# First full version of a fused two-layer graph network with residual layer norms: on-chip edge sorting, run sums, and software-pipelined node loops on all five engines

A Trainium2 kernel in raw Bass, reviewed for correctness before it was run.

## The reference

~~~python
import numpy as np
import jax
import jax.numpy as jnp
def _softmax(x, axis=-1):
    return jax.nn.softmax(x, axis=axis)
def _gelu(x):
    return jax.nn.gelu(x, approximate=True)
def _silu(x):
    return jax.nn.silu(x)
def _sigmoid(x):
    return jax.nn.sigmoid(x)
def _layernorm(x, axis=-1, eps=1e-05):
    m = jnp.mean(x, axis=axis, keepdims=True)
    v = jnp.var(x, axis=axis, keepdims=True)
    return (x - m) / jnp.sqrt(v + eps)
def _scatter_add(tgt, idx, src, axis=0):
    return tgt.at[idx].add(src)
def _segment_sum(src, seg, n):
    return jax.ops.segment_sum(src, seg, n)
kernel_name = 'mk_gnn_resnorm_d2_gnn_r64_fb11b2'
def setup_inputs(seed: int=0):
    np.random.seed(seed)
    _w = jnp.asarray
    def _rec_inputs():
        import jax
        import jax.numpy as jnp
        _gk = jax.random.key(seed)
        x = -8.776e-05 + 1 * jax.random.normal(jax.random.fold_in(_gk, 1), (10000, 512), jnp.float32)
        src = jax.random.randint(jax.random.fold_in(_gk, 2), (2500,), 0, 10000, jnp.int32)
        dst = jnp.minimum((10000 * jax.random.uniform(jax.random.fold_in(_gk, 3), (2500,)) ** 2.0).astype(jnp.int32), 9999)
        _o = jnp.argsort(dst, stable=True)
        src = src[_o]
        dst = dst[_o]
        edge_weight = jax.random.uniform(jax.random.fold_in(_gk, 12), (2500,), jnp.float32, 0.0, 0.999996)
        return (x, src, dst, edge_weight)
    x, src, dst, edge_weight = _rec_inputs()
    def _L0_gnn_setup():
        import jax, jax.numpy as jnp
        import numpy as np
        N = 10000
        E = 2500
        D_IN = 512
        D_OUT = 512
        key = jax.random.key(seed)
        k1, k2, k3, k4, k5 = jax.random.split(key, 5)
        x = jax.random.normal(k1, (N, D_IN), dtype=jnp.float32)
        edge_index = jax.random.randint(k2, (2, E), 0, N, dtype=jnp.int64)
        edge_attr = jax.random.uniform(k3, (E,), dtype=jnp.float32)
        W = jax.random.normal(k4, (D_IN, D_OUT), dtype=jnp.float32) * 0.05
        b = jax.random.normal(k5, (D_OUT,), dtype=jnp.float32) * 0.05
        return {'x': x, 'edge_index': edge_index, 'edge_attr': edge_attr, 'W': W, 'b': b}
    _L0_gnn_all = _L0_gnn_setup()
    _L0_gnn_in = {k: v for k, v in _L0_gnn_all.items() if k in ('W', 'b')}
    del _L0_gnn_all
    def _L1_gnn_setup():
        import jax, jax.numpy as jnp
        import numpy as np
        N = 50000
        E = 6250
        D_IN = 512
        D_HID = 32
        D_OUT = 512
        key = jax.random.key(seed)
        k1, k2, k3, k4 = jax.random.split(key, 4)
        x = jax.random.normal(k1, (N, D_IN), dtype=jnp.float32)
        edge_index = jax.random.randint(k2, (2, E), 0, N, dtype=jnp.int64)
        W1 = jax.random.normal(k3, (D_IN, D_HID), dtype=jnp.float32) * (1.0 / np.sqrt(D_IN))
        b1 = jnp.zeros((D_HID,), dtype=jnp.float32)
        W2 = jax.random.normal(k4, (D_HID, D_OUT), dtype=jnp.float32) * (1.0 / np.sqrt(D_HID))
        b2 = jnp.zeros((D_OUT,), dtype=jnp.float32)
        return {'x': x, 'edge_index': edge_index, 'W1': W1, 'b1': b1, 'W2': W2, 'b2': b2}
    _L1_gnn_all = _L1_gnn_setup()
    _L1_gnn_in = {k: v for k, v in _L1_gnn_all.items() if k in ('W1', 'b1', 'W2', 'b2')}
    del _L1_gnn_all
    return {'x': x, 'src': src, 'dst': dst, 'edge_weight': edge_weight, 'L0_gnn_W': _L0_gnn_in['W'], 'L0_gnn_b': _L0_gnn_in['b'], 'L1_gnn_W1': _L1_gnn_in['W1'], 'L1_gnn_b1': _L1_gnn_in['b1'], 'L1_gnn_W2': _L1_gnn_in['W2'], 'L1_gnn_b2': _L1_gnn_in['b2']}
def reference(x, src, dst, edge_weight, L0_gnn_W, L0_gnn_b, L1_gnn_W1, L1_gnn_b1, L1_gnn_W2, L1_gnn_b2):
    import jax
    import jax.numpy as jnp
    def _L0_gnn_ref(x, edge_index, edge_attr, W, b):
        import jax, jax.numpy as jnp
        import numpy as np
        N = 10000
        E = 2500
        D_IN = 512
        D_OUT = 512
        n = x.shape[0]
        row, col = (edge_index[0], edge_index[1])
        loop = jnp.arange(n, dtype=edge_index.dtype)
        row_f = jnp.concatenate([row, loop])
        col_f = jnp.concatenate([col, loop])
        ew = jnp.concatenate([edge_attr, jnp.ones((n,), dtype=edge_attr.dtype)])
        deg = jax.ops.segment_sum(ew, col_f, num_segments=n)
        dinv = jnp.where(deg > 0, jax.lax.rsqrt(deg), 0.0)
        norm = dinv[row_f] * ew * dinv[col_f]
        h = x @ W
        msg = h[row_f] * norm[:, None]
        out = jax.ops.segment_sum(msg, col_f, num_segments=n)
        return out + b
    def _L1_gnn_ref(x, edge_index, W1, b1, W2, b2):
        import jax, jax.numpy as jnp
        import numpy as np
        N = 50000
        E = 6250
        D_IN = 512
        D_HID = 32
        D_OUT = 512
        h = jax.nn.relu(x @ W1 + b1) @ W2 + b2
        row, col = (edge_index[0], edge_index[1])
        agg = jax.ops.segment_sum(h[col], row, num_segments=h.shape[0])
        return h + agg
    edge_index = jnp.stack([src, dst])
    x = _layernorm(x + _L0_gnn_ref(x, edge_index, edge_weight, L0_gnn_W, L0_gnn_b), axis=-1)
    x = _layernorm(x + _L1_gnn_ref(x, edge_index, L1_gnn_W1, L1_gnn_b1, L1_gnn_W2, L1_gnn_b2), axis=-1)
    return x
_drawn_inputs = setup_inputs
def setup_inputs(seed=0):
    import zlib
    import numpy as np
    out = dict(_drawn_inputs(seed))
    spreads = {'L1_gnn_b1': (0.0, 0.1), 'L1_gnn_b2': (0.0, 0.1)}
    factors = {}
    for name, (base, spread) in spreads.items():
        noise = np.random.default_rng([zlib.crc32(name.encode()), seed]).standard_normal(out[name].shape)
        drawn = base * np.exp(spread * noise) if base else spread * noise
        out[name] = jnp.asarray(drawn.astype(out[name].dtype))
    for name, factor in factors.items():
        out[name] = (out[name] * factor).astype(out[name].dtype)
    return out
~~~

## The kernel

A first version; none has passed the check yet.

The kernel runs both graph layers and both layer norms in one launch. It ranks the edges by key with comparison counts on TensorE and permutes them by one-hot matmuls. It sums each run of equal keys per 128-edge tile and gathers the sums back by node with indirect DMAs. Normalised rows stay resident in the large `Y` buffer between the layers, and the setup scratch lives in the part of `Y` that is filled last. Products use a high/low float32r split to keep fp32 accuracy, and each engine runs a hand-pipelined loop ordered by semaphores.

~~~python
from contextlib import ExitStack
import concourse.bass as bass
from concourse import mybir
F32 = mybir.dt.float32
F32R = mybir.dt.float32r
BF16 = mybir.dt.bfloat16
I32 = mybir.dt.int32
I16 = mybir.dt.int16
ALU = mybir.AluOpType
ACT = mybir.ActivationFunctionType
P = 128
EPS = 1e-5
SMALLEST_DEGREE = 1e-30
NO_ROW = 8192.0
def before(q, k, n, m):
    return q + (k - n) // m, (k - n) % m
def wait(eng, sem, value):
    if not isinstance(value, int) or value > 0:
        eng.wait_ge(sem, value)
def steps(eng, total, head, tail, m, step):
    assert head % m == 0
    rounds = (total - head - tail) // m
    for s in range(head):
        step(s // m, s % m)
    with eng.Fori(0, rounds) as r:
        for k in range(m):
            step(r + head // m, k)
    for s in range(head + rounds * m, total):
        step(s // m, s % m)
def graph_layers(nc, x, src, dst, ew, w, b, w1, b1, w2, b2, out):
    N, D = x.shape
    E = src.shape[0]
    H = w1.shape[1]
    KC = D // P
    NT = -(-N // P)
    TAIL = N - (NT - 1) * P
    ET = -(-E // P)
    EP = E // ET
    assert EP * ET == E and EP <= P and D == KC * P
    K2 = H + 1
    S3 = 3 * K2
    sums0 = nc.dram_tensor("edge_sums_0", (ET * P, D), F32).ap()
    sums1 = nc.dram_tensor("edge_sums_1", (ET * P, H), F32).ap()
    hidden = nc.dram_tensor("hidden", (N, H), F32).ap()
    with ExitStack() as ctx:
        def sb(name, shape, dt=F32):
            return ctx.enter_context(nc.sbuf_tensor(name, shape, dt))
        def sem(name):
            return ctx.enter_context(nc.semaphore(name))
        def sems(name, n):
            return [sem(f"{name}{i}") for i in range(n)]
        Y = sb("Y", [P, NT * D])
        taken = [12 * D]
        def scratch(words):
            at = taken[0]
            taken[0] += words
            assert taken[0] <= NT * D
            return Y[:, at:at + words]
        iota_col = scratch(P)
        iota_part = sb("iota_part", [P, 1])
        ident = sb("ident", [P, P])
        below = scratch(P)
        last_row = sb("last_row", [P, 1])
        ones = scratch(P)
        one = sb("one", [1, 1])
        eps = sb("eps", [P, 1])
        bias = sb("bias", [P, D])
        w_hi = sb("w_hi", [P, KC, D], F32R)
        w_lo = sb("w_lo", [P, KC, D], F32R)
        w1_sb = sb("w1_sb", [P, KC, H])
        b1_sb = sb("b1_sb", [1, H])
        dinv = sb("dinv", [P, NT])
        run_end = sb("run_end", [P, 2, NT], I32)
        fan = sb("fan", [P, NT])
        edge = sb("edge", [P, 2, 3, ET])
        edge_row = sb("edge_row", [P, 2, ET], I32)
        coef = scratch(ET)
        x_t = sb("x_t", [P, 2, D])
        z_t = sb("z_t", [P, 2, D])
        zT_hi = sb("zT_hi", [P, 2, KC, P], F32R)
        zT_lo = sb("zT_lo", [P, 2, KC, P], F32R)
        xb_t = sb("xb_t", [P, 2, D])
        y_t = sb("y_t", [P, 2, D])
        yT = sb("yT", [P, 2, KC, P])
        r_t = sb("r_t", [P, 2, H])
        end_idx = sb("end_idx", [P, 4], I32)
        stats = sb("stats", [P, 4, 6])
        mv = sb("mv", [P, 4, 2])
        sd = sb("sd", [P, 4])
        rstd = sb("rstd", [P, 4])
        shift = sb("shift", [P, 4])
        psum = ctx.enter_context(nc.psum_tensor("psum", [P, 8, 512], F32))
        key_col_i = scratch(2 * ET).bitcast(I32)[0:EP, :].rearrange("p (g t) -> p g t", g=2)
        ew_col = scratch(ET)[0:EP, :]
        cols = scratch(2 * ET)[0:EP, :].rearrange("p (g t) -> p g t", g=2)
        key_row_i = scratch(2 * E).bitcast(I32).rearrange("p (g e) -> p g e", g=2)
        twice = scratch(ET)[0:EP, :]
        row_keys = scratch(E // 2).bitcast(I16)
        greater = scratch(E).bitcast(BF16).rearrange("p (s e) -> p s e", s=2)
        tied = scratch(P).bitcast(BF16).rearrange("p (s e) -> p s e", s=2)
        ones16 = scratch(1).bitcast(BF16)
        zeros16 = scratch(P // 2).bitcast(BF16)
        ints = scratch(2 * ET).bitcast(I32).rearrange("p (s t) -> p s t", s=2)
        parts = scratch(2 * ET).rearrange("p (s t) -> p s t", s=2)
        hot_lo = scratch(ET * P).rearrange("p (t c) -> p t c", t=ET)
        hot_hi = scratch(ET * ET).rearrange("p (t c) -> p t c", t=ET)
        placed = scratch(3 * ET * ET).rearrange("p (t v c) -> p t v c", t=ET, v=3)
        node_hi = scratch(2 * ET * NT).rearrange("p (t v c) -> p t v c", t=ET, v=2)
        count_ = scratch(3 * NT).rearrange("p (s c) -> p s c", s=3)
        flat = scratch(2 * NT).rearrange("p (s c) -> p s c", s=2)
        lookup = scratch(2 * P).rearrange("p (s c) -> p s c", s=2)
        found = scratch(NT)
        src_inv = scratch(ET)
        gathered = scratch(ET * D).rearrange("p (t c) -> p t c", t=ET)
        w_f = scratch(KC * D).rearrange("p (c n) -> p c n", c=KC)
        same = xb_t[:, :, 0:P]
        open_run = xb_t[:, :, P:2 * P]
        sum_t = y_t
        prev_key = sb("prev_key", [P, 2])
        M2 = 4
        v_t = [x_t[:, 0, :], x_t[:, 1, :], xb_t[:, 0, :], xb_t[:, 1, :]]
        small = z_t[:, 0, :].rearrange("p (s c) -> p s c", s=M2)
        hid_t = small[:, :, 0:H]
        agg_t = small[:, :, H:2 * H]
        sum33 = z_t[:, 1, 0:M2 * K2].rearrange("p (s c) -> p s c", s=M2)
        w2_parts = w_hi[0:S3, 0, :]
        w2_f = x_t[0:S3, 0, :]
        w2_h = w_lo[0:S3, 1, :]
        w2_l = x_t[0:S3, 1, :]
        is_mid = y_t[0:S3, 0, D - 2:D]
        split = yT[:, 0, :, 0:S3]
        splitT = zT_hi[0:S3, 1, :, :]
        spare = (yT[:, 1, :, :].rearrange("p c n -> p (c n)"), z_t[:, 1, D // 2:D])
        def gathered1(t):
            per = D // H
            return spare[t // per][:, t % per * H:(t % per + 1) * H]
        edges_in = sem("edges_in")
        rows_in = sem("rows_in")
        weights_in = sem("weights_in")
        small_in = sem("small_in")
        w2_in = sem("w2_in")
        iotas_done = sem("iotas_done")
        dve_seq = sem("dve_seq")
        dve_consts = sem("dve_consts")
        row_key_down = sem("row_key_down")
        compared = sem("compared")
        counted = sem("counted")
        ranks_taken = sem("ranks_taken")
        placed_ready = sem("placed_ready")
        permuted = sem("permuted")
        hist_ready = sem("hist_ready")
        hist_done = sem("hist_done")
        prefix_ready = sem("prefix_ready")
        prefix_done = sem("prefix_done")
        degree_ready = sem("degree_ready")
        degree_root = sem("degree_root")
        dinv_ready = sem("dinv_ready")
        lo_row = sem("lo_row")
        lo_hot = sem("lo_hot")
        looked_up = sem("looked_up")
        look_taken = sem("look_taken")
        edges_sorted = sem("edges_sorted")
        coef_ready = sem("coef_ready")
        edge_rows_in = [sems("edge_rows_in", ET), sems("edge_hid_in", ET)]
        key_row = sem("key_row")
        same_ready = sem("same_ready")
        tile_summed = sem("tile_summed")
        sum_copied = sem("sum_copied")
        sum_stored = sems("sum_stored", 2)
        x_in = sems("x_in", 2)
        end_prep = sem("end_prep")
        acc_in = sems("acc_in", 2)
        xb_done = sem("xb_done")
        z_done = sem("z_done")
        zT_done = sem("zT_done")
        hi_done = sem("hi_done")
        lo_done = sem("lo_done")
        prod_done = sem("prod_done")
        u_done = sem("u_done")
        stats_done = sem("stats_done")
        mv_done = sem("mv_done")
        sd_done = sem("sd_done")
        rstd_done = sem("rstd_done")
        shift_done = sem("shift_done")
        y_done = sem("y_done")
        y_kept = sems("y_kept", 2)
        yT_done = sem("yT_done")
        yT_copied = sem("yT_copied")
        pre_done = sem("pre_done")
        r_done = sem("r_done")
        r_stored = sems("r_stored", 2)
        hid_in = sems("hid_in", M2)
        end_prep2 = sem("end_prep2")
        agg_in = sems("agg_in", M2)
        add_done = sem("add_done")
        hi2_done = sem("hi2_done")
        split_done = sem("split_done")
        splitT_done = sem("splitT_done")
        splitT_copied = sem("splitT_copied")
        prod2_done = sem("prod2_done")
        v_done = sem("v_done")
        stats2_done = sem("stats2_done")
        mv2_done = sem("mv2_done")
        sd2_done = sem("sd2_done")
        rstd2_done = sem("rstd2_done")
        shift2_done = sem("shift2_done")
        out_done = sem("out_done")
        out_stored = sems("out_stored", M2)
        block = ctx.enter_context(nc.Block())
        def times(sem_list, k, t_before, m):
            return sem_list[k], 16 * (t_before + 1)
        @block.sync
        def _(sp):
            for g, a in enumerate((dst, src)):
                sp.dma_start(key_col_i[:, g, :], a.rearrange("(p t) -> p t", p=EP)).then_inc(edges_in, 16)
            sp.dma_start(ew_col, ew.rearrange("(p t) -> p t", p=EP)).then_inc(edges_in, 16)
            for g, a in enumerate((dst, src)):
                sp.dma_start(key_row_i[:, g, :], a.rearrange("(a e) -> a e", a=1).to_broadcast([P, E])).then_inc(rows_in, 16)
            sp.dma_start(w_f, w.rearrange("(c p) n -> p c n", p=P)).then_inc(weights_in, 16)
            sp.dma_start(bias[:], b.rearrange("(a n) -> a n", a=1).to_broadcast([P, D])).then_inc(small_in, 16)
            sp.dma_start(w1_sb[:], w1.rearrange("(c p) n -> p c n", p=P)).then_inc(small_in, 16)
            sp.dma_start(b1_sb[:], b1.rearrange("(a n) -> a n", a=1)).then_inc(small_in, 16)
            def load_x(q, k):
                t = 2 * q + k
                wait(sp, z_done, t - 1)
                wait(sp, xb_done, t - 1)
                if isinstance(t, int) and t == NT - 1:
                    sp.dma_start(x_t[0:TAIL, k, :], x[t * P:N, :]).then_inc(x_in[k], 16)
                else:
                    sp.dma_start(x_t[:, k, :], x[bass.ds(t * P, P), :]).then_inc(x_in[k], 16)
            load_x(0, 0)
            load_x(0, 1)
            def store_sum(g, t):
                sp.wait_ge(sum_copied, g * ET + t + 1)
                dest, cols_ = ((sums0, D), (sums1, H))[g]
                sp.dma_start(dest[t * P:(t + 1) * P, :], sum_t[:, t % 2, 0:cols_]).then_inc(sum_stored[t % 2], 16)
            for t in range(ET):
                store_sum(0, t)
            def layer1_step(q, k):
                s = 2 * q + k
                static = isinstance(s, int)
                if not static or s + 2 < NT:
                    load_x(*before(q, k, -2, 2))
                if not static or 0 <= s - 2 < NT:
                    t, kk = s - 2, k
                    sp.wait_ge(y_done, t + 1)
                    sp.dma_start(Y[:, bass.ds(t * D, D)], y_t[:, kk, :]).then_inc(y_kept[kk], 16)
                if not static or 0 <= s - 4 < NT:
                    t, kk = s - 4, k
                    sp.wait_ge(r_done, t + 1)
                    if static and t == NT - 1:
                        sp.dma_start(hidden[t * P:N, :], r_t[0:TAIL, kk, :]).then_inc(r_stored[kk], 16)
                    else:
                        sp.dma_start(hidden[bass.ds(t * P, P), :], r_t[:, kk, :]).then_inc(r_stored[kk], 16)
            steps(sp, NT + 4, 4, 8, 2, layer1_step)
            sp.wait_ge(prod_done, NT)
            for c in range(3):
                sp.dma_start(w2_f[c * K2:c * K2 + H, :], w2).then_inc(w2_in, 16)
                sp.dma_start(w2_f[c * K2 + H:(c + 1) * K2, :], b2.rearrange("(a n) -> a n", a=1)).then_inc(w2_in, 16)
            for t in range(ET):
                store_sum(1, t)
            def load_hidden(q, k):
                t = M2 * q + k
                wait(sp, add_done, t - M2 + 1)
                if isinstance(t, int) and t == 0:
                    for kk in range(2):
                        sp.wait_ge(r_stored[kk], 16 * ((NT - kk + 1) // 2))
                if isinstance(t, int) and t == NT - 1:
                    sp.dma_start(hid_t[0:TAIL, k, :], hidden[t * P:N, :]).then_inc(hid_in[k], 16)
                else:
                    sp.dma_start(hid_t[:, k, :], hidden[bass.ds(t * P, P), :]).then_inc(hid_in[k], 16)
            for t in range(M2):
                load_hidden(0, t)
            def layer2_step(q, k):
                s = M2 * q + k
                static = isinstance(s, int)
                if not static or s + M2 < NT:
                    load_hidden(q + 1, k)
                if not static or 0 <= s - 1 < NT:
                    qq, kk = before(q, k, 1, M2)
                    t = s - 1
                    sp.wait_ge(out_done, t + 1)
                    if static and t == NT - 1:
                        sp.dma_start(out[t * P:N, :], v_t[kk][0:TAIL, :]).then_inc(out_stored[kk], 16)
                    else:
                        sp.dma_start(out[bass.ds(t * P, P), :], v_t[kk]).then_inc(out_stored[kk], 16)
            steps(sp, NT + 1, M2, M2 + 2, M2, layer2_step)
            for k in range(M2):
                sp.wait_ge(out_stored[k], 16 * ((NT - k + M2 - 1) // M2))
        @block.gpsimd
        def _(pool):
            pool.iota(iota_col, [[1, P]], base=0, channel_multiplier=0,
                      allow_small_or_imprecise_dtypes=True).then_inc(iotas_done, 1)
            pool.iota(iota_part[:], [[0, 1]], base=0, channel_multiplier=1,
                      allow_small_or_imprecise_dtypes=True).then_inc(iotas_done, 1)
            pool.wait_ge(edges_sorted, 1)
            for t in range(ET):
                pool.indirect_dma_start(gathered[:, t, :], None, x,
                                        bass.IndirectOffsetOnAxis(ap=edge_row[:, 0, t:t + 1], axis=0),
                                        bounds_check=N - 1, oob_is_err=False).then_inc(edge_rows_in[0][t], 16)
            last_sum = pool.to_reg(ET * P - 1)
            def node_sums(q, k):
                t = 2 * q + k
                static = isinstance(t, int)
                if not static or t < NT:
                    wait(pool, zT_done, t - 1)
                    pool.tensor_copy(end_idx[:, k:k + 1], run_end[:, 0, bass.ds(t, 1)]).then_inc(end_prep, 1)
                    pool.memset(z_t[:, k, :], 0.0).then_inc(end_prep, 1)
                    pool.wait_ge(end_prep, 2 * t + 2)
                if not static or t >= 2:
                    pool.wait_ge(x_in[k], 16 * q)
                    wait(pool, u_done, t - 3)
                    pool.tensor_tensor(xb_t[:, k, :], x_t[:, k, :], bias[:], ALU.add).then_inc(xb_done, 1)
                if not static or t < NT:
                    pool.indirect_dma_start(z_t[:, k, :], None, sums0,
                                            bass.IndirectOffsetOnAxis(ap=end_idx[:, k:k + 1], axis=0),
                                            bounds_check=last_sum, oob_is_err=False).then_inc(acc_in[k], 16)
            for k in range(2):
                pool.wait_ge(sum_stored[k], 16 * (ET // 2))
            pool.wait_ge(prefix_done, 4)
            pool.wait_ge(small_in, 16 * 3)
            steps(pool, NT + 2, 4, 3, 2, node_sums)
            for k in range(2):
                pool.wait_ge(r_stored[k], 16 * ((NT - k + 1) // 2))
            for t in range(ET):
                pool.indirect_dma_start(gathered1(t), None, hidden,
                                        bass.IndirectOffsetOnAxis(ap=edge_row[:, 1, t:t + 1], axis=0),
                                        bounds_check=N - 1, oob_is_err=False).then_inc(edge_rows_in[1][t], 16)
            def node_sums2(q, k):
                t = M2 * q + k
                static = isinstance(t, int)
                if not static or t >= 1:
                    wait(pool, end_prep2, 2 * t)
                if not static or t < NT:
                    wait(pool, add_done, t - M2 + 1)
                    pool.tensor_copy(end_idx[:, k:k + 1], run_end[:, 1, bass.ds(t, 1)]).then_inc(end_prep2, 1)
                    pool.memset(agg_t[:, k, :], 0.0).then_inc(end_prep2, 1)
                if not static or t >= 1:
                    kk = (k - 1) % M2
                    pool.indirect_dma_start(agg_t[:, kk, :], None, sums1,
                                            bass.IndirectOffsetOnAxis(ap=end_idx[:, kk:kk + 1], axis=0),
                                            bounds_check=last_sum, oob_is_err=False).then_inc(agg_in[kk], 16)
            for k in range(2):
                pool.wait_ge(sum_stored[k], 16 * ET)
            steps(pool, NT + 1, M2, 2, M2, node_sums2)
        @block.scalar
        def _(act):
            act.wait_ge(degree_ready, 1)
            nc.scalar.activation(count_[:, 2, :], count_[:, 2, :], ACT.Sqrt).then_inc(degree_root, 1)
            def copy_sum(g, t):
                act.wait_ge(tile_summed, g * ET + t + 1)
                n = g * (ET // 2) + t // 2
                wait(act, sum_stored[t % 2], 16 * n)
                c = (D, H)[g]
                nc.scalar.copy(sum_t[:, t % 2, 0:c], psum[:, 4 + t % 2, 0:c]).then_inc(sum_copied, 1)
            for t in range(ET):
                copy_sum(0, t)
            def layer1_step(q, k):
                s = 2 * q + k
                static = isinstance(s, int)
                if not static or s < NT:
                    act.wait_ge(zT_done, s + 1)
                    wait(act, prod_done, s - 1)
                    nc.scalar.copy(zT_hi[:, k, :, :].rearrange("p c n -> p (c n)"), psum[:, k, :]).then_inc(hi_done, 1)
                if not static or 0 <= s - 3 < NT:
                    t, kk = s - 3, (k - 3) % 2
                    act.wait_ge(yT_done, t + 1)
                    wait(act, pre_done, t - 1)
                    nc.scalar.copy(yT[:, kk, :, :].rearrange("p c n -> p (c n)"), psum[:, 4 + kk, :]).then_inc(yT_copied, 1)
                if not static or 0 <= s - 4 < NT:
                    t, kk = s - 4, k
                    act.wait_ge(pre_done, t + 1)
                    wait(act, r_stored[kk], 16 * (q - 2))
                    nc.scalar.activation(r_t[:, kk, :], psum[:, 6 + kk, 0:H], ACT.Relu).then_inc(r_done, 1)
                if not static or 0 <= s - 2 < NT:
                    t, kk = s - 2, k
                    act.wait_ge(mv_done, t + 1)
                    nc.scalar.activation(sd[:, kk:kk + 1], mv[:, kk, 1:2], ACT.Sqrt, bias=eps[:, 0:1]).then_inc(sd_done, 1)
                    act.wait_ge(shift_done, t + 1)
                    nc.scalar.activation(y_t[:, kk, :], y_t[:, kk, :], ACT.Identity, bias=shift[:, kk:kk + 1],
                                         scale=rstd[:, kk:kk + 1]).then_inc(y_done, 1)
            steps(act, NT + 4, 4, 5, 2, layer1_step)
            for t in range(ET):
                copy_sum(1, t)
            def layer2_step(q, k):
                s = M2 * q + k
                static = isinstance(s, int)
                if not static or s < NT:
                    act.wait_ge(splitT_done, s + 1)
                    wait(act, prod2_done, s - M2 + 1)
                    nc.scalar.copy(splitT[:, k, :], psum[0:S3, 4 + k % 2, 0:P]).then_inc(splitT_copied, 1)
                if not static or 0 <= s - 1 < NT:
                    t, kk = s - 1, (k - 1) % M2
                    act.wait_ge(mv2_done, t + 1)
                    nc.scalar.activation(sd[:, kk:kk + 1], mv[:, kk, 1:2], ACT.Sqrt, bias=eps[:, 0:1]).then_inc(sd2_done, 1)
                if not static or 0 <= s - 2 < NT:
                    t, kk = s - 2, (k - 2) % M2
                    act.wait_ge(shift2_done, t + 1)
                    nc.scalar.activation(v_t[kk], v_t[kk], ACT.Identity, bias=shift[:, kk:kk + 1],
                                         scale=rstd[:, kk:kk + 1]).then_inc(out_done, 1)
            steps(act, NT + 2, M2, 3, M2, layer2_step)
        @block.vector
        def _(dve):
            seq = [0]
            def then(ins):
                seq[0] += 1
                ins.then_inc(dve_seq, 1)
                dve.wait_ge(dve_seq, seq[0])
            dve.memset(ones, 1.0)
            dve.memset(one[:], 1.0)
            dve.memset(eps[:], EPS)
            dve.memset(ones16, 1.0)
            dve.memset(zeros16, 0.0)
            dve.memset(fan[:], 1.0)
            dve.wait_ge(iotas_done, 2)
            dve.tensor_scalar(ident[:], iota_col, iota_part[:, 0:1], None, ALU.is_equal)
            dve.tensor_scalar(below, iota_col, iota_part[:, 0:1], None, ALU.is_gt)
            then(dve.tensor_scalar(last_row[:], iota_part[:], float(P - 1), None, ALU.is_equal))
            dve.engine_nop().then_inc(dve_consts, 1) if False else dve.memset(prev_key[:], 0.0).then_inc(dve_consts, 1)
            dve.wait_ge(edges_in, 48)
            then(dve.tensor_copy(cols, key_col_i))
            def sort_edges(g):
                dve.wait_ge(rows_in, 32)
                dve.tensor_scalar(twice, cols[:, g, :], 2.0, None, ALU.mult)
                then(dve.tensor_scalar(row_keys.rearrange("q (t p) -> q t p", t=ET),
                                       key_row_i[:, g, :].rearrange("q (p t) -> q t p", t=ET),
                                       2.0, 1.0, ALU.mult, ALU.add))
                def compare(q, k):
                    t = 2 * q + k
                    n = g * ET + t
                    here = row_keys[0:EP, bass.ds(t * EP, EP)]
                    wait(dve, compared, n)
                    dve.tensor_scalar(here, here, 1.0, None, ALU.subtract).then_inc(row_key_down, 1)
                    dve.wait_ge(row_key_down, n + 1)
                    wait(dve, counted, n - 1)
                    dve.tensor_scalar(greater[0:EP, k, :], row_keys[0:EP, :], twice[:, bass.ds(t, 1)], None, ALU.is_gt)
                    dve.scalar_tensor_tensor(tied[0:EP, k, 0:EP], here, twice[:, bass.ds(t, 1)], below[0:EP, 0:EP],
                                             ALU.is_equal, ALU.mult).then_inc(compared, 1)
                steps(dve, ET, 2, 0, 2, compare)
                dve.wait_ge(counted, (g + 1) * ET)
                then(dve.tensor_copy(ints[0:EP, 0, :], psum[0:EP, 0, 0:ET]))
                dve.tensor_scalar(ints[0:EP, 1, :], ints[0:EP, 0, :], P - 1, None, ALU.bitwise_and)
                then(dve.tensor_scalar(ints[0:EP, 0, :], ints[0:EP, 0, :], 7, None, ALU.logical_shift_right))
                then(dve.tensor_copy(parts[0:EP], ints[0:EP]))
                dve.tensor_tensor(hot_lo[0:EP], iota_col[0:EP, None, 0:P].to_broadcast([EP, ET, P]),
                                  parts[0:EP, 1, :, None].to_broadcast([EP, ET, P]), ALU.is_equal)
                then(dve.tensor_tensor(hot_hi[0:EP], iota_col[0:EP, None, 0:ET].to_broadcast([EP, ET, ET]),
                                       parts[0:EP, 0, :, None].to_broadcast([EP, ET, ET]), ALU.is_equal))
                dve.tensor_tensor(placed[0:EP, :, 0, :], hot_hi[0:EP],
                                  cols[:, g, :, None].to_broadcast([EP, ET, ET]), ALU.mult)
                last = dve.tensor_tensor(placed[0:EP, :, 1, :], hot_hi[0:EP],
                                         cols[:, 1 - g, :, None].to_broadcast([EP, ET, ET]), ALU.mult)
                if g == 0:
                    last = dve.tensor_tensor(placed[0:EP, :, 2, :], hot_hi[0:EP],
                                             ew_col[:, :, None].to_broadcast([EP, ET, ET]), ALU.mult)
                else:
                    last = dve.tensor_copy(placed[0:EP, :, 2, :], hot_hi[0:EP])
                last.then_inc(placed_ready, 1)
                dve.wait_ge(permuted, g + 1)
                then(dve.tensor_copy(edge[:, g, :, :].rearrange("p v t -> p (v t)"), psum[:, 1, 0:3 * ET]))
                dve.tensor_copy(edge_row[:, g, :], edge[:, g, 1, :]).then_inc(edges_sorted, 1)
            def count_nodes(g):
                then(dve.tensor_copy(ints[0:EP, 0, :], cols[:, g, :]))
                dve.tensor_scalar(ints[0:EP, 1, :], ints[0:EP, 0, :], P - 1, None, ALU.bitwise_and)
                then(dve.tensor_scalar(ints[0:EP, 0, :], ints[0:EP, 0, :], 7, None, ALU.logical_shift_right))
                then(dve.tensor_copy(parts[0:EP], ints[0:EP]))
                dve.tensor_tensor(hot_lo[0:EP], iota_col[0:EP, None, 0:P].to_broadcast([EP, ET, P]),
                                  parts[0:EP, 1, :, None].to_broadcast([EP, ET, P]), ALU.is_equal)
                then(dve.tensor_tensor(node_hi[0:EP, :, 0, :], iota_col[0:EP, None, 0:NT].to_broadcast([EP, ET, NT]),
                                       parts[0:EP, 0, :, None].to_broadcast([EP, ET, NT]), ALU.is_equal))
                dve.tensor_tensor(node_hi[0:EP, :, 1, :], node_hi[0:EP, :, 0, :],
                                  ew_col[:, :, None].to_broadcast([EP, ET, NT]), ALU.mult).then_inc(hist_ready, 1)
                dve.wait_ge(hist_done, g + 1)
                then(dve.tensor_copy(count_[:, 0:2, :].rearrange("p v c -> p (v c)"), psum[:, 2, 0:2 * NT]))
                if g == 0:
                    then(dve.tensor_scalar(count_[:, 1, :], count_[:, 1, :], 1.0, None, ALU.add))
                    dve.tensor_scalar(count_[:, 2, :], count_[:, 1, :], SMALLEST_DEGREE, None,
                                      ALU.max).then_inc(degree_ready, 1)
                else:
                    dve.tensor_scalar(fan[:], count_[:, 0, :], 1.0, None, ALU.add)
                then(dve.memset(flat[:, 0, 0:1], 0.0))
                then(dve.tensor_copy(flat[:, 0, 1:NT], count_[:, 0, 0:NT - 1]))
                at, width = 0, 1
                while width < NT:
                    dve.tensor_copy(flat[:, 1 - at, 0:width], flat[:, at, 0:width])
                    then(dve.tensor_tensor(flat[:, 1 - at, width:NT], flat[:, at, width:NT],
                                           flat[:, at, 0:NT - width], ALU.add))
                    at, width = 1 - at, 2 * width
                dve.memset(found, 0.0).then_inc(prefix_ready, 1)
                assert at == 1
                dve.tensor_scalar(flat[:, 0, :], count_[:, 0, :], 0.0, NO_ROW, ALU.is_equal, ALU.mult).then_inc(prefix_done, 1)
                dve.wait_ge(prefix_ready, 2 * g + 2)
                dve.wait_ge(prefix_done, 2 * g + 1)
                dve.scalar_tensor_tensor(run_end[:, g, :], psum[:, 3, 0:NT], -1.0, flat[:, 0, :],
                                         ALU.add, ALU.add).then_inc(prefix_done, 1)
                if g == 0:
                    dve.wait_ge(degree_root, 1)
                    then(dve.reciprocal(found, count_[:, 2, :]))
                    then(dve.scalar_tensor_tensor(dinv[:], count_[:, 1, :], 0.0, found, ALU.is_gt, ALU.mult))
            def edge_weights():
                then(dve.tensor_scalar(ints[:, 1, :], edge_row[:, 0, :], P - 1, None, ALU.bitwise_and))
                then(dve.tensor_scalar(ints[:, 0, :], edge_row[:, 0, :], 7, None, ALU.logical_shift_right))
                dve.tensor_copy(parts, ints).then_inc(dinv_ready, 1)
                dve.wait_ge(dinv_ready, 1)
                for t in range(ET):
                    k = t % 2
                    dve.wait_ge(lo_row, t + 1)
                    dve.tensor_scalar(lookup[:, k, :], psum[:, 4 + k, 0:P], iota_part[:, 0:1], None,
                                      ALU.is_equal).then_inc(lo_hot, 1)
                    dve.wait_ge(looked_up, t + 1)
                    dve.scalar_tensor_tensor(found, iota_col[:, 0:NT], parts[:, 0, t:t + 1], psum[:, 6 + k, 0:NT],
                                             ALU.is_equal, ALU.mult, accum_out=src_inv[:, t:t + 1]).then_inc(look_taken, 1)
                dve.wait_ge(look_taken, ET)
                then(dve.tensor_tensor(coef, edge[:, 0, 2, :], src_inv, ALU.mult))
            def match_keys(g):
                for t in range(ET):
                    k, n = t % 2, g * ET + t
                    weight = (coef[:, t:t + 1], edge[:, 1, 2, t:t + 1])[g]
                    dve.wait_ge(key_row, n + 1)
                    wait(dve, tile_summed, n - 1)
                    dve.tensor_scalar(same[:, k, :], psum[:, k, 0:P], edge[:, g, 0, t:t + 1], weight,
                                      ALU.is_equal, ALU.mult)
                    if t > 0:
                        dve.tensor_scalar(open_run[:, k, :], psum[:, k, 0:P], prev_key[:, 1 - k:2 - k], last_row[:, 0:1],
                                          ALU.is_equal, ALU.mult)
                    dve.tensor_copy(prev_key[:, k:k + 1], psum[:, k, P - 1:P]).then_inc(same_ready, 1)
                    dve.wait_ge(same_ready, n + 1)
            sort_edges(0)
            count_nodes(0)
            edge_weights()
            sort_edges(1)
            count_nodes(1)
            dve.wait_ge(weights_in, 16)
            then(dve.tensor_copy(w_hi[:], w_f))
            dve.tensor_tensor(w_lo[:], w_f, w_hi[:].bitcast(F32), ALU.subtract)
            match_keys(0)
            def make_z(q, k):
                dve.wait_ge(x_in[k], 16 * (q + 1))
                dve.wait_ge(acc_in[k], 16 * (q + 1))
                t = 2 * q + k
                dve.scalar_tensor_tensor(z_t[:, k, :], x_t[:, k, :], dinv[:, bass.ds(t, 1)], z_t[:, k, :],
                                         ALU.mult, ALU.add).then_inc(z_done, 1)
            make_z(0, 0)
            def layer1_step(q, k):
                s = 2 * q + k
                static = isinstance(s, int)
                has_u = not static or 0 <= s - 2 < NT
                t, kk = s - 2, k
                if has_u:
                    dve.wait_ge(prod_done, t + 1)
                    dve.wait_ge(xb_done, t + 1)
                    wait(dve, yT_done, t - 1)
                    wait(dve, y_kept[kk], 16 * (q - 1))
                    dve.scalar_tensor_tensor(y_t[:, kk, :], psum[:, 2 + kk, :], dinv[:, bass.ds(t, 1)], xb_t[:, kk, :],
                                             ALU.mult, ALU.add).then_inc(u_done, 1)
                    dve.wait_ge(u_done, t + 1)
                    dve.bn_stats(stats[:, kk, :], y_t[:, kk, :]).then_inc(stats_done, 1)
                    dve.wait_ge(iotas_done, 2)
                    dve.wait_ge(stats_done, t + 1)
                    dve.bn_aggr(mv[:, kk, :], stats[:, kk, :]).then_inc(mv_done, 1)
                if not static or s < NT:
                    dve.wait_ge(hi_done, s + 1)
                    wait(dve, prod_done, s - 1)
                    dve.tensor_tensor(zT_lo[:, k, :, :].rearrange("p c n -> p (c n)"), psum[:, k, :],
                                      zT_hi[:, k, :, :].rearrange("p c n -> p (c n)").bitcast(F32),
                                      ALU.subtract).then_inc(lo_done, 1)
                if has_u:
                    dve.wait_ge(sd_done, t + 1)
                    wait(dve, y_done, t - 1)
                    dve.reciprocal(rstd[:, kk:kk + 1], sd[:, kk:kk + 1]).then_inc(rstd_done, 1)
                    dve.wait_ge(rstd_done, t + 1)
                    dve.scalar_tensor_tensor(shift[:, kk:kk + 1], mv[:, kk, 0:1], -1.0, rstd[:, kk:kk + 1],
                                             ALU.mult, ALU.mult).then_inc(shift_done, 1)
                if not static or s + 1 < NT:
                    make_z(*before(q, k, -1, 2))
            steps(dve, NT + 4, 4, 5, 2, layer1_step)
            dve.wait_ge(prod_done, NT)
            match_keys(1)
            dve.wait_ge(w2_in, 16 * 6)
            then(dve.tensor_copy(w2_h, w2_f))
            dve.tensor_scalar(is_mid[:, 0:1], iota_part[0:S3, :], float(K2), None, ALU.is_ge)
            then(dve.tensor_scalar(is_mid[:, 1:2], iota_part[0:S3, :], float(2 * K2), None, ALU.is_lt))
            then(dve.tensor_tensor(is_mid[:, 0:1], is_mid[:, 0:1], is_mid[:, 1:2], ALU.mult))
            then(dve.tensor_scalar(is_mid[:, 1:2], is_mid[:, 0:1], -1.0, 1.0, ALU.mult, ALU.add))
            then(dve.tensor_tensor(w2_l, w2_f, w2_h.bitcast(F32), ALU.subtract))
            then(dve.tensor_scalar(w2_l, w2_l, is_mid[:, 0:1], None, ALU.mult))
            then(dve.scalar_tensor_tensor(w2_parts, w2_h.bitcast(F32), is_mid[:, 1:2], w2_l, ALU.mult, ALU.add))
            def make_split(q, k):
                t = M2 * q + k
                dve.wait_ge(hid_in[k], 16 * (q + 1))
                dve.wait_ge(agg_in[k], 16 * (q + 1))
                dve.tensor_copy(sum33[:, k, H:K2], fan[:, bass.ds(t, 1)])
                dve.tensor_tensor(sum33[:, k, 0:H], hid_t[:, k, :], agg_t[:, k, :], ALU.add).then_inc(add_done, 1)
                dve.wait_ge(add_done, t + 1)
                wait(dve, splitT_done, t - M2 + 1)
                halves = split[:, k, :].rearrange("p (s c) -> p s c", s=3)
                dve.tensor_copy(halves[:, 0:2, :].bitcast(F32R),
                                sum33[:, k, None, :].to_broadcast([P, 2, K2])).then_inc(hi2_done, 1)
                dve.wait_ge(hi2_done, t + 1)
                dve.tensor_tensor(halves[:, 2, :].bitcast(F32R), sum33[:, k, :], halves[:, 0, :], ALU.subtract).then_inc(split_done, 1)
            make_split(0, 0)
            make_split(0, 1)
            def layer2_step(q, k):
                s = M2 * q + k
                static = isinstance(s, int)
                if not static or s + 2 < NT:
                    make_split(*before(q, k, -2, M2))
                if not static or s < NT:
                    t = s
                    dve.wait_ge(prod2_done, t + 1)
                    wait(dve, out_stored[k], 16 * q)
                    dve.tensor_tensor(v_t[k], psum[:, k, :], Y[:, bass.ds(t * D, D)], ALU.add).then_inc(v_done, 1)
                    dve.wait_ge(v_done, t + 1)
                    dve.bn_stats(stats[:, k, :], v_t[k]).then_inc(stats2_done, 1)
                    dve.wait_ge(iotas_done, 2)
                    dve.wait_ge(stats2_done, t + 1)
                    dve.bn_aggr(mv[:, k, :], stats[:, k, :]).then_inc(mv2_done, 1)
                if not static or 0 <= s - 1 < NT:
                    t, kk = s - 1, (k - 1) % M2
                    dve.wait_ge(sd2_done, t + 1)
                    wait(dve, out_done, t - M2 + 1)
                    dve.reciprocal(rstd[:, kk:kk + 1], sd[:, kk:kk + 1]).then_inc(rstd2_done, 1)
                    dve.wait_ge(rstd2_done, t + 1)
                    dve.scalar_tensor_tensor(shift[:, kk:kk + 1], mv[:, kk, 0:1], -1.0, rstd[:, kk:kk + 1],
                                             ALU.mult, ALU.mult).then_inc(shift2_done, 1)
            steps(dve, NT + 1, M2, 4, M2, layer2_step)
        @block.tensor
        def _(pe):
            pe.wait_ge(dve_consts, 1)
            def count_ranks(g):
                pe.matmul(psum[0:EP, 0, 0:ET], zeros16[0:EP, 0:EP], zeros16[0:EP, 0:ET], start=True, stop=False,
                          skip_group_check=True)
                def count(q, k):
                    t = 2 * q + k
                    pe.wait_ge(compared, g * ET + t + 1)
                    for c in range(ET):
                        pe.matmul(psum[0:EP, 0, c:c + 1], greater[0:EP, k, c * EP:(c + 1) * EP], ones16[0:EP, 0:1],
                                  start=False, stop=False, skip_group_check=True)
                    pe.matmul(psum[0:EP, 0, bass.ds(t, 1)], tied[0:EP, k, 0:EP], ones16[0:EP, 0:1],
                              start=False, stop=False, skip_group_check=True).then_inc(counted, 1)
                steps(pe, ET, 2, 0, 2, count)
                pe.wait_ge(placed_ready, g + 1)
                for t in range(ET):
                    mm = pe.matmul(psum[:, 1, 0:3 * ET], hot_lo[0:EP, t, :],
                                   placed[0:EP, t, :, :].rearrange("p v c -> p (v c)"), start=t == 0, stop=t == ET - 1)
                mm.then_inc(permuted, 1)
                pe.wait_ge(hist_ready, g + 1)
                for t in range(ET):
                    mm = pe.matmul(psum[:, 2, 0:2 * NT], hot_lo[0:EP, t, :],
                                   node_hi[0:EP, t, :, :].rearrange("p v c -> p (v c)"), start=t == 0, stop=t == ET - 1)
                mm.then_inc(hist_done, 1)
                pe.wait_ge(prefix_ready, 2 * g + 1)
                pe.matmul(psum[:, 3, 0:NT], ones, flat[:, 1, :], start=True, stop=False)
                pe.matmul(psum[:, 3, 0:NT], below, count_[:, 0, :], start=False, stop=False)
                pe.matmul(psum[:, 3, 0:NT], ident[:], count_[:, 0, :], start=False, stop=True).then_inc(prefix_ready, 1)
            def row_of(out_ap, column):
                return pe.matmul(out_ap, column.to_broadcast([P, P]), ident[:], start=True, stop=True)
            def look_up():
                pe.wait_ge(dinv_ready, 1)
                row_of(psum[:, 4, 0:P], parts[:, 1, 0:1]).then_inc(lo_row, 1)
                for t in range(ET):
                    k = t % 2
                    if t + 1 < ET:
                        wait(pe, lo_hot, t)
                        row_of(psum[:, 5 - k, 0:P], parts[:, 1, t + 1:t + 2]).then_inc(lo_row, 1)
                    pe.wait_ge(lo_hot, t + 1)
                    wait(pe, look_taken, t - 1)
                    pe.matmul(psum[:, 6 + k, 0:NT], lookup[:, k, :], dinv[:], start=True, stop=True).then_inc(looked_up, 1)
            def sum_runs(g):
                c = (D, H)[g]
                if g == 0:
                    pe.wait_ge(edges_sorted, 1)
                    pe.wait_ge(look_taken, ET)
                row_of(psum[:, 0, 0:P], edge[:, g, 0, 0:1]).then_inc(key_row, 1)
                for t in range(ET):
                    k, n = t % 2, g * ET + t
                    if t + 1 < ET:
                        wait(pe, same_ready, n)
                        row_of(psum[:, 1 - k, 0:P], edge[:, g, 0, t + 1:t + 2]).then_inc(key_row, 1)
                    pe.wait_ge(same_ready, n + 1)
                    pe.wait_ge(edge_rows_in[g][t], 16)
                    wait(pe, sum_copied, n - 1)
                    rows = gathered[:, t, :] if g == 0 else gathered1(t)
                    mm = pe.matmul(psum[:, 4 + k, 0:c], same[:, k, :], rows, start=True, stop=t == 0)
                    if t > 0:
                        pe.wait_ge(sum_copied, n)
                        mm = pe.matmul(psum[:, 4 + k, 0:c], open_run[:, k, :], sum_t[:, 1 - k, 0:c], start=False, stop=True)
                    mm.then_inc(tile_summed, 1)
            count_ranks(0)
            look_up()
            pe.wait_ge(edges_sorted, 1)
            count_ranks(1)
            sum_runs(0)
            def layer1_step(q, k):
                s = 2 * q + k
                static = isinstance(s, int)
                if not static or s < NT:
                    pe.wait_ge(z_done, s + 1)
                    wait(pe, hi_done, s - 1)
                    wait(pe, lo_done, s - 1)
                    for c in range(KC):
                        mm = pe.transpose(psum[:, k, c * P:(c + 1) * P], z_t[:, k, c * P:(c + 1) * P], ident[:])
                    mm.then_inc(zT_done, 1)
                if not static or 0 <= s - 3 < NT:
                    t, kk = s - 3, (k - 3) % 2
                    pe.wait_ge(y_done, t + 1)
                    wait(pe, yT_copied, t - 1)
                    for c in range(KC):
                        mm = pe.transpose(psum[:, 4 + kk, c * P:(c + 1) * P], y_t[:, kk, c * P:(c + 1) * P], ident[:])
                    mm.then_inc(yT_done, 1)
                if not static or 0 <= s - 1 < NT:
                    t, kk = s - 1, (k - 1) % 2
                    pe.wait_ge(hi_done, t + 1)
                    pe.wait_ge(lo_done, t + 1)
                    wait(pe, u_done, t - 1)
                    n = 0
                    for c in range(KC):
                        for a, bb in ((zT_hi, w_hi), (zT_hi, w_lo), (zT_lo, w_hi)):
                            mm = pe.matmul(psum[:, 2 + kk, :], a[:, kk, c, :], bb[:, c, :], start=n == 0, stop=n == 3 * KC - 1)
                            n += 1
                    mm.then_inc(prod_done, 1)
                if not static or 0 <= s - 3 < NT:
                    t, kk = s - 3, (k - 3) % 2
                    pe.wait_ge(yT_copied, t + 1)
                    wait(pe, r_done, t - 1)
                    pre = psum[:, 6 + kk, 0:H]
                    pe.matmul(pre, one[:].to_broadcast([1, P]), b1_sb[:], start=True, stop=False)
                    for c in range(KC):
                        mm = pe.matmul(pre, yT[:, kk, c, :], w1_sb[:, c, :], start=False, stop=c == KC - 1)
                    mm.then_inc(pre_done, 1)
            pe.wait_ge(same_ready, 1)
            pe.wait_ge(small_in, 16 * 3)
            steps(pe, NT + 4, 4, 5, 2, layer1_step)
            sum_runs(1)
            def transpose_split(q, k):
                t = M2 * q + k
                pe.wait_ge(split_done, t + 1)
                wait(pe, splitT_copied, t - 1)
                pe.transpose(psum[0:S3, 4 + k % 2, 0:P], split[:, k, :], ident[:]).then_inc(splitT_done, 1)
            transpose_split(0, 0)
            def layer2_step(q, k):
                s = M2 * q + k
                static = isinstance(s, int)
                if not static or s + 1 < NT:
                    transpose_split(*before(q, k, -1, M2))
                pe.wait_ge(splitT_copied, s + 1)
                wait(pe, v_done, s - M2 + 1)
                pe.matmul(psum[:, k, :], splitT[:, k, :], w2_parts, start=True, stop=True).then_inc(prod2_done, 1)
            steps(pe, NT, M2, 3, M2, layer2_step)
_INS = ['x', 'src', 'dst', 'edge_weight', 'L0_gnn_W', 'L0_gnn_b', 'L1_gnn_W1', 'L1_gnn_b1', 'L1_gnn_W2', 'L1_gnn_b2']
def kernel(**inputs):
    import numpy as _np
    import concourse.bacc as _bacc
    from concourse import mybir as _mybir
    from concourse.bass_utils import run_bass_kernel_spmd as _run
    nc = _bacc.Bacc("TRN2", target_bir_lowering=False, num_devices=1)
    arrays, args = {}, []
    for name in _INS:
        a = _np.ascontiguousarray(inputs[name])
        arrays[f"in_{name}_dram"] = a
        args.append(nc.dram_tensor(f"in_{name}_dram", a.shape, _mybir.dt.from_np(a.dtype), kind="ExternalInput").ap())
    out = nc.dram_tensor("out_0_dram", inputs["x"].shape, _mybir.dt.float32, kind="ExternalOutput").ap()
    graph_layers(nc, *args, out)
    r = _run(nc, [arrays], core_ids=[0])
    return r.results[0]["out_0_dram"]
~~~

## The check

The check is the build for the chip, then a run in the instruction-level simulator with its race detector on. The run must end, and the outputs must be finite and agree with the reference within bounds. The ways it can end:

A. it passes
B. a data race: two accesses to the same memory (SBUF, PSUM or DRAM) that nothing orders, a PSUM bank conflict among them
C. a semaphore race: a wait that different increments can meet, or an increment or clear that is not ordered with a wait and can change what the wait sees
D. deadlock or hang: instructions wait on each other for ever, whether the build finds the cycle, the simulator stops, or the run times out
E. NaN or inf turns up in an output or on the way
F. wrong values: finite, but they differ from the reference by more than the check allows
G. a read of memory that was never written or still holds another tile's data, or an access out of bounds
H. the build refuses the kernel: no space, an operand or instruction that the hardware rules do not allow, or a check of the builder such as low-precision accumulation
I. the chip stops the program with an error

## The review, before the run

Sizes: NT=79, TAIL=16, ET=20, EP=125, S3=99.

**Space.** `Y` takes 161,792 B per partition. With the other tensors padded to 32 B the total is about 212,640 B, against roughly 212,992 B usable. It fits by a few hundred bytes. Scratch ends at word 36,049 of 40,448.

**Sort.** `row_keys` holds 2·key+1 (at most 19,999, inside int16), and chunk t drops by one at trip t. Ties are therefore ordered by (t, p), and `tied`/`below` settle the diagonal, so ranks are unique. `row_key_down`, `compared` and `counted` order the two `greater` slots. Pad ranks 2500..2559 get weight zero.

**Prefix and degree.** The scan makes seven flips, so `assert at == 1` holds. `prefix_ready` is raised alternately by VectorE and TensorE, each after waiting for the other. Empty nodes get an index of at least 8191, above 2559, so the gather skips them and the memset zero remains.

**PSUM.** Layer 1 uses banks 0/1 for zT, 2/3 for the product, 4/5 for yT and 6/7 for pre. Each reuse waits for its reader (`hi_done`/`lo_done`, `u_done`, `yT_copied`, `r_done`). The ScalarE and VectorE reads of bank k are ordered by `hi_done`. Layer 2 waits on `v_done` and `splitT_copied`. No collision found.

**Loop counts.** The dynamic ranges of `steps` stay inside NT on every engine. The final `out_stored` counts 20, 20, 20, 19 are right. Tracing both pipelines trip by trip shows no cyclic wait.

**Aliases.**
- `x_t` reused for `w2_f` is safe, because SP has waited for `y_done` 79, which implies `xb_done` 79.
- `xb_t` reused for `same` is covered through `xb_done` and `u_done`, and `z_t` for `hid_t`/`agg_t` and `yT` for `split`/`gathered1` are covered through `r_stored`.
- Stale rows of the tail tile are finite and never stored to `hidden` or `out`.

**Numerics.** The three-term hi/lo products, the `fan`·b2 column and the `is_mid` selection match the algebra. Run carries through `prev_key` and `last_row` are correct.

**Least trusted place: the end of life of `y_t` and the last `Y` stores.** SP issues `sp.dma_start(Y[:, bass.ds(t * D, D)], y_t[:, kk, :]).then_inc(y_kept[kk], 16)`. The only wait on that semaphore anywhere is VectorE's `wait(dve, y_kept[kk], 16 * (q - 1))`, which protects the reuse of a slot two tiles later.
- The last slot 0 wait is at s=80, q=40. It asks for 624, which covers tiles 0..76. Tile 78 brings the count to 640.
- The last slot 1 wait is at s=79, q=39. It asks for 608, which covers tiles up to 75. Tile 77 brings it to 624.

No engine waits for 640 or 624 afterwards, so the stores of tiles 77 and 78 have no observed completion. Three later accesses conflict with them:
- `copy_sum(1, t)` on ScalarE writes `sum_t = y_t`, columns 0:32, of both slots. It waits on `tile_summed` and on `sum_stored`, which counts other DMAs. The pending stores still read those bytes.
- `is_mid = y_t[0:S3, 0, D - 2:D]` is written by VectorE over the source of tile 78's store.
- Layer 2 reads `Y[:, bass.ds(t * D, D)]` for t=77 and 78 after `prod2_done` and `out_stored` only.

The nearest thing to an ordering is that SP issues the `hidden` stores of tiles 77 and 78 later on the same queue, and `r_stored` is waited for. The Trainium skill's page "DMA: Bandwidth & Descriptors" says completion is not FIFO per issuing engine and that only the DMA's own full semaphore count shows the data has landed. So `r_stored` does not stand in for `y_kept`. In simulated time the stores finish long before the conflicting accesses, so values should still be right. A detector that follows semaphores would report the pair. A detector that treats one queue as ordered would let it through, and that is the main route to a pass.

Chances: A 23%, B 60%, C 2%, D 2%, E 1%, F 3%, G 2%, H 6%, I 1%.

Forecast: B

## The result

The version passed the check.

## Why

The place in question is the end of life of `y_t` and the last `Y` stores. The counts in the review are right. VectorE's last waits on `y_kept` ask for 624 in slot 0 and 608 in slot 1, while the totals reach 640 and 624. Nothing waits on `y_kept` for the stores of tiles 77 and 78.

By the DMA page's rules another semaphore covers them. SP's loop runs s = 0..82. It issues the `Y` store of tile 77 at s = 79 and that of tile 78 at s = 80. The `hidden` stores of tiles 77 and 78 follow at s = 81 and s = 82 on the same queue. The Pool engine then waits on `pool.wait_ge(r_stored[k], 16 * ((NT - k + 1) // 2))`, which is 640 and 624, the full totals.

The DMA page says each engine's semaphore increment lands only after every earlier write from that engine. By its rule for the engine count, the 128-partition `Y` stores use 16 engines. So do the `hidden` stores, the 16-row tail included. All the engines that carried a `Y` store therefore also report a later `hidden` store.

The later accesses hang on that wait:
- The gathers into `gathered1(t)` raise `edge_hid_in`, and PE waits for it before `tile_summed`.
- ScalarE's `copy_sum(1, t)` waits on `tile_summed` before it writes `sum_t`, the alias of `y_t`.
- VectorE reaches `is_mid` only after `match_keys(1)`, which waits on `tile_summed` past the first tile of that phase.
- Layer 2's reads of `Y` come after those.

Two slips would have cut this chain: issuing the `hidden` stores from another queue, or moving the last `Y` stores behind them. Neither was run.

The other risky places:
- **Slot reuse of `y_t`.** At tile t VectorE waits for `y_kept[kk]` at 16·(t//2), which counts exactly the slot's earlier stores. A value 16 lower would let `u` overwrite a row still being stored.
- **Rank accumulation.** The zero matmul with `start=True` clears the bank's written-bits and sets them on the 20 columns. Every later count adds with `start=False`. A `start=True` on each column would have cleared its neighbours' bits, and their next counts would have overwritten instead of added.
- **Empty nodes.** `NO_ROW` lifts their index to 8191 or more, above the bound of 2559. The gather skips them, so the memset zero stays. Pool's wait for `end_prep` (`end_prep2` in layer 2) keeps the memset from overwriting rows that the gather does fill.
- **Padding edges.** Ranks 2500..2559 receive zeros from `placed`, so their key reads as 0. Their weight is 0 too, so they add nothing to node 0.
- **Shared `z_t` and `yT`.** `sum33` takes words 0..131 of `z_t[:, 1, :]`, and `gathered1` starts at word 256. `yT` is reused only after `r_stored`, which follows `r_done` and so `pre_done`.
- **Scratch in `Y`.** It begins at tile 12. Its last readers are `match_keys(0)` and `sum_runs(0)`, and the chain to `y_done` of tile 12 runs through both.

The pass does not show how the race detector ordered the last two `Y` stores. It may follow queue order, or apply a per-engine rule like the one above. It may also simply not have held that pair against later accesses. No run with those lines changed is shown.

## On a chip

The order of the last two `Y` stores rests on the DMA page's account of strongly ordered increments and of how many engines a transfer uses, together with SP's issue order in the code. Both of the last two `hidden` stores are issued after both `Y` stores, so either one on 16 engines is enough. A build that split both over fewer than 16 engines would lose that cover, and the simulator run shown does not say which split a chip would use. The run shown does not settle the accuracy of the ScalarE square roots and of the float32r products on a chip.

## The review in hindsight

The forecast was B and the version passed. The wrong step is "So `r_stored` does not stand in for `y_kept`." It took the page's warning that completion is not FIFO per issuing engine and applied it without working out the engine counts.

The page's example is a later transfer on one engine that says nothing about the other fifteen of an earlier one. Here the earlier store spans 128 partitions and the later ones 128 and 16 rows, so all use 16 engines. The same page's rule on strongly ordered increments then gives the order the review said was missing. `TAIL = N - (NT - 1) * P` = 16 and the slices of `r_t` would have shown this before any run.

The review also stopped one link short. It named the same-queue `hidden` stores and `r_stored`, but did not follow them through `edge_hid_in` and `tile_summed` to `copy_sum(1, t)` and `is_mid`. The counts of `y_kept` themselves were right, and so was the remark that a detector which treats a queue as ordered would let the version through.

## What to carry to other kernels

When a DMA's own semaphore is never waited to its full total, look for a later DMA on the same queue that is, and follow that wait to each access that needs the order. Then count the engines both transfers use: on the sync and scalar queues a later completion covers an earlier one only on engines they share. A dedicated wait for the DMA's own full count at the end of a phase does not depend on tile shapes, and it is the ordering that the DMA page offers kernel authors.
